# A change to a kernel

A Trainium2 kernel in Tile for eight cores. Each change is traced through the code before it is run; then its result is given, and at the end why.

## The inputs

From the reference program:

~~~python
kernel_name = 'mk_perceiver_d1_seqx_r4_427319'
~~~

The reference program's inputs, by name, type and shape, before any split over the cores:

~~~text
x: bfloat16 [16, 64, 256]
ctx_1024: bfloat16 [16, 1601, 256]
L0_xattn_Wq: bfloat16 [256, 1024]
L0_xattn_Wkv: bfloat16 [256, 2048]
L0_xattn_Wo: bfloat16 [1024, 256]
L0_xattn_ln_g: bfloat16 [256]
L0_xattn_ln_b: bfloat16 [256]
L0_attn_q_heads: bfloat16 [256, 256]
L0_attn_k_heads: bfloat16 [256, 256]
L0_attn_v_heads: bfloat16 [256, 256]
L0_attn_output_proj: bfloat16 [256, 256]
L0_ffn_Wgate: bfloat16 [256, 8]
L0_ffn_bgate: bfloat16 [8]
L0_ffn_W1: bfloat16 [8, 256, 512]
L0_ffn_b1: bfloat16 [8, 512]
L0_ffn_W2: bfloat16 [8, 256, 512]
L0_ffn_b2: bfloat16 [8, 512]
L0_ffn_Wg: bfloat16 [8, 512, 512]
L0_ffn_bg: bfloat16 [8, 512]
L0_ffn_Wl: bfloat16 [8, 512, 512]
L0_ffn_bl: bfloat16 [8, 512]
L0_ffn_W3: bfloat16 [8, 512, 256]
L0_ffn_b3: bfloat16 [8, 256]
~~~

## The kernel

This version passes the check below.

~~~python
import concourse.bass as bass
from contextlib import contextmanager
import concourse.tile as tile
from concourse import mybir
FP32 = mybir.dt.float32
BF16 = mybir.dt.bfloat16
I32 = mybir.dt.int32
ALU = mybir.AluOpType
ACTF = mybir.ActivationFunctionType
RANKS = [list(range(8))]
ALL = ("core_a", "core_b", "hbm")
def input_shard_spec():
    e3 = (ALL, None, None)
    e2 = (ALL, None)
    return {
        "x": e3,
        "ctx_1024": e3,
        "L0_ffn_W1": e3,
        "L0_ffn_W2": e3,
        "L0_ffn_Wg": e3,
        "L0_ffn_Wl": e3,
        "L0_ffn_W3": e3,
        "L0_ffn_b1": e2,
        "L0_ffn_b2": e2,
        "L0_ffn_bg": e2,
        "L0_ffn_bl": e2,
        "L0_ffn_b3": e2,
    }
def kernel(tc, ins, outs):
    nc = tc.nc
    out = outs[0]
    LOOK = 2
    DEN = 1e30
    NK, NT, TAIL, TPAD, EPS = 1601, 13, 65, 80, 1e-5
    with (
        tc.sbuf_pool(name="const", bufs=1) as cp,
        tc.sbuf_pool(name="big", bufs=1) as bp,
        tc.sbuf_pool(name="work", bufs=2) as wp,
        tc.sbuf_pool(name="att", bufs=5) as ap_,
        tc.psum_pool(name="ps_s", bufs=3) as pss,
        tc.psum_pool(name="ps_acc", bufs=1) as psa,
        tc.psum_pool(name="ps_t", bufs=3) as pst,
    ):
        def ps(name):
            return pss.tile([128, 512], FP32, name=name, tag="s")
        def pt(name, dt=FP32):
            return pst.tile([128, 512 if dt == FP32 else 1024], dt, name=name, tag="t")
        zz = cp.tile([128, 512], BF16, name="zz")
        onesc = cp.tile([128, 1], BF16, name="onesc")
        tiny = cp.tile([1, 8], FP32, name="tiny")
        nc.vector.memset(tiny[:], 0.0)
        nc.scalar.activation(tiny[:, 4:8], tiny[:, 0:4], ACTF.Exp)
        nc.vector.memset(zz[:], 0.0)
        xf = cp.tile([128, 256], BF16, name="xf")
        wkv = bp.tile([128, 2, 2048], BF16, name="wkv")
        wq = bp.tile([128, 2, 1024], BF16, name="wq")
        gb = cp.tile([128, 2, 2], BF16, name="gb")
        wkv_d = ins["L0_xattn_Wkv"].rearrange("(h p) n -> p h n", p=128)
        wq_d = ins["L0_xattn_Wq"].rearrange("(h p) n -> p h n", p=128)
        ctx_sb = [bp.tile([128, NT, 256], BF16, name=f"ctx{b}") for b in range(2)]
        xh = [bp.tile([128, NT, 256], BF16, name=f"xh{b}") for b in range(2)]
        xhT = [bp.tile([128, NT, 2, 128], BF16, name=f"xhT{b}") for b in range(2)]
        ctx_d = [ins["ctx_1024"][b, 0:1536, :].rearrange("(p k) d -> p k d", p=128) for b in range(2)]
        def ctx_load(eng, b, k0, k1):
            if k0 < 12:
                eng.dma_start(out=ctx_sb[b][:, k0:min(k1, 12), :], in_=ctx_d[b][:, k0:min(k1, 12), :])
            if k1 == NT:
                eng.dma_start(out=ctx_sb[b][0:TAIL, 12, :], in_=ins["ctx_1024"][b, 1536:NK, :])
        wo = bp.tile([128, 8, 256], BF16, name="wo")
        WA = ("q_heads", "k_heads", "v_heads", "output_proj")
        wa = bp.tile([128, 4, 2, 256], BF16, name="wa")
        waA = bp.tile([128, 4, 2, 2, 128], BF16, name="waA")
        w1 = bp.tile([128, 2, 512], BF16, name="w1")
        w2 = bp.tile([128, 2, 512], BF16, name="w2")
        wg = bp.tile([128, 4, 512], BF16, name="wg")
        wl = bp.tile([128, 4, 512], BF16, name="wl")
        w3 = bp.tile([128, 4, 256], BF16, name="w3")
        fb = cp.tile([128, 4, 4], BF16, name="fb")
        wg9 = cp.tile([128, 2, 9], BF16, name="wg9")
        bg9 = cp.tile([128, 9], BF16, name="bg9")
        b3 = cp.tile([1, 2, 256], BF16, name="b3")
        with tc.manual_schedule(engines={mybir.EngineType.SP}):
            nc.sync.dma_start(out=xf[:], in_=ins["x"].rearrange("b s d -> (b s) d"))
            nc.sync.dma_start(out=wkv[:, :, 0:512], in_=wkv_d[:, :, 0:512])
            ctx_load(nc.sync, 0, 0, 2)
            nc.sync.dma_start(out=wq[:, :, 0:512], in_=wq_d[:, :, 0:512])
            ctx_load(nc.sync, 0, 2, 4)
            nc.sync.dma_start(out=wkv[:, :, 512:1024], in_=wkv_d[:, :, 512:1024])
            nc.sync.dma_start(out=wq[:, :, 512:1024], in_=wq_d[:, :, 512:1024])
            ctx_load(nc.sync, 0, 4, 8)
            nc.sync.dma_start(out=gb[:, 1, :], in_=ins["L0_xattn_ln_b"].rearrange("(h p) -> p h", p=128))
            ctx_load(nc.sync, 0, 8, 13)
            nc.sync.dma_start(out=wkv[:, :, 1024:2048], in_=wkv_d[:, :, 1024:2048])
            ctx_load(nc.sync, 1, 0, 6)
            ctx_load(nc.sync, 1, 6, 13)
            nc.sync.dma_start(out=wo[:], in_=ins["L0_xattn_Wo"].rearrange("(t p) n -> p t n", p=128))
        nc.scalar.dma_start(out=gb[:, 0, :], in_=ins["L0_xattn_ln_g"].rearrange("(h p) -> p h", p=128))
        ident = cp.tile([128, 128], BF16, name="ident")
        mm = cp.tile([128, 2, 256], BF16, name="mm")
        tk = cp.tile([128, 2, 256], BF16, name="tk")
        tv = cp.tile([128, 2, 256], BF16, name="tv")
        cmask = cp.tile([128, 64], BF16, name="cmask")
        cmask8 = cp.tile([128, 8, 64], BF16, name="cmask8")
        keep = cp.tile([128, 8, 64], BF16, name="keep")
        hmask = cp.tile([128, 8, 64], BF16, name="hmask")
        cst = [cp.tile([128, NT, 6], FP32, name=f"cst{b}") for b in range(2)]
        cmv = [cp.tile([128, NT, 2], FP32, name=f"cmv{b}") for b in range(2)]
        crs = [cp.tile([128, NT], FP32, name=f"crs{b}") for b in range(2)]
        gbf = cp.tile([128, 2], FP32, name="gbf")
        mhalf = cp.tile([128, 8], FP32, name="mhalf")
        def warm(n):
            wt = ps("warm")
            for _ in range(n):
                nc.tensor.matmul(wt[:], lhsT=zz[:, 0:128], rhs=zz[:], start=True, stop=True)
        warm(6)
        def rsqrt_ops(dst, var, p, n, tag):
            v = wp.tile([128, n], FP32, name="rv" + tag)
            if tag == "l":
                V = nc.vector
                y = wp.tile([128, n], FP32, name="ry" + tag)
                t = wp.tile([128, n], FP32, name="rt" + tag)
                u = wp.tile([128, n], FP32, name="ru" + tag)
                V.tensor_scalar(out=v[p], in0=var, scalar1=EPS, scalar2=None, op0=ALU.add)
                V.tensor_scalar(out=y[p].bitcast(I32), in0=v[p].bitcast(I32), scalar1=-0.5, scalar2=float(0x5F3759DF), op0=ALU.mult, op1=ALU.add)
                V.scalar_tensor_tensor(out=t[p], in0=y[p], scalar=y[p], in1=v[p], op0=ALU.mult, op1=ALU.mult)
                V.tensor_scalar(out=u[p], in0=t[p], scalar1=0.375, scalar2=-1.25, op0=ALU.mult, op1=ALU.add)
                V.tensor_tensor(out=u[p], in0=u[p], in1=t[p], op=ALU.mult)
                yield V.scalar_tensor_tensor(out=dst, in0=u[p], scalar=1.875, in1=y[p], op0=ALU.add, op1=ALU.mult)
                return
            yield nc.gpsimd.tensor_scalar(out=v[p], in0=var, scalar1=EPS, scalar2=None, op0=ALU.add)
            yield nc.gpsimd.tensor_tensor(out=dst, in0=v[p], in1=mhalf[p, 0:n], op=ALU.pow)
        def layernorm(dst, src, p, tag):
            st = wp.tile([128, 6], FP32, name="st" + tag)
            mv = wp.tile([128, 2], FP32, name="mv" + tag)
            rs = wp.tile([128, 1], FP32, name="rs" + tag)
            nc.vector.bn_stats(st[p], src)
            nc.vector.bn_aggr(mv[p], st[p])
            for _ in rsqrt_ops(rs[p], mv[p, 1:2], p, 1, "l"):
                pass
            nc.vector.tensor_scalar(out=dst, in0=src, scalar1=mv[p, 0:1], scalar2=rs[p], op0=ALU.subtract, op1=ALU.mult)
        def transposes(dst, src, p, nblk, eng):
            n = p.stop - p.start
            t_ = pt("ptr", BF16)
            for i in range(nblk):
                nc.tensor.transpose(t_[:, i * n:(i + 1) * n], src[:, i * 128:(i + 1) * 128], ident[p, p])
            eng(dst, t_[:, 0:nblk * n].rearrange("p (i n) -> p i n", i=nblk))
        def transposes2(dst, src, r, eng):
            t_ = pt("ptr", BF16)
            for i in range(2):
                nc.tensor.transpose(t_[:, i * 128:(i + 1) * 128], src[:, i * 128:(i + 1) * 128], ident[:])
            eng(dst, t_[:, 0:256].rearrange("p (i n) -> p i n", i=2)[:, :, r])
        full = slice(0, 128)
        xn = cp.tile([128, 256], BF16, name="xn")
        xnT = cp.tile([128, 2, 128], BF16, name="xnT")
        qT = cp.tile([128, 2, 8, 64], BF16, name="qT")
        wkT = cp.tile([128, 8, 256], BF16, name="wkT")
        QT = bp.tile([128, 2, 2, 16, 64], BF16, name="QT")
        def wkT_part(j):
            pw = pt("pw")
            for t in range(2):
                for hd in range(2):
                    nc.tensor.matmul(pw[:, t * 256:(t + 1) * 256], lhsT=wkv[:, hd, (2 * j + t) * 128:(2 * j + t + 1) * 128],
                                     rhs=tk[:, hd, :], start=(hd == 0), stop=(hd == 1))
            nc.scalar.copy(wkT[:, 2 * j:2 * j + 2, :], pw[:].rearrange("p (t n) -> p t n", t=2))
        def q_part(b, g, eng=None):
            pq = pt("pq")
            for t in range(4):
                for hd in range(2):
                    nc.tensor.matmul(pq[:, t * 64:(t + 1) * 64], lhsT=wq[:, hd, (4 * g + t) * 128:(4 * g + t + 1) * 128],
                                     rhs=xnT[:, hd, 64 * b:64 * b + 64], start=(hd == 0), stop=(hd == 1))
            dst, src = qT[:, b, 4 * g:4 * g + 4, :], pq[:, 0:256].rearrange("p (t n) -> p t n", t=4)
            if eng:
                eng.tensor_scalar(out=dst, in0=src, scalar1=0.125, scalar2=None, op0=ALU.mult)
            else:
                nc.scalar.activation(dst, src, ACTF.Copy, scale=0.125)
        def q_both():
            pq = pt("pq")
            for t in range(4):
                for hd in range(2):
                    nc.tensor.matmul(pq[:, t * 128:(t + 1) * 128], lhsT=wq[:, hd, (4 + t) * 128:(5 + t) * 128],
                                     rhs=xnT[:, hd, :], start=(hd == 0), stop=(hd == 1))
            for b in range(2):
                nc.scalar.activation(qT[:, b, 4:8, :], pq[:].rearrange("p (t c n) -> p c t n", t=4, c=2)[:, b], ACTF.Copy, scale=0.125)
        def Q_both(par, half):
            pQ = pt("pQ")
            o = 64 * par
            for i in range(4):
                nc.tensor.matmul(pQ[:, i * 128:(i + 1) * 128], lhsT=wkT[o:o + 64, 4 + i, half * 128:half * 128 + 128],
                                 rhs=qT[o:o + 64, :, 4 + i, :], start=True, stop=True)
            for b in range(2):
                dst = QT[:, half, b, 8:16, :].rearrange("p (t two) q -> p two t q", two=2)[:, par]
                nc.scalar.copy(dst, pQ[:].rearrange("p (t c q) -> p c t q", t=4, c=2)[:, b])
        def Q_part(b, g, odd=None):
            for par in range(2):
                pQ = ps("pQ")
                o = 64 * par
                for half in range(2):
                    for i in range(4):
                        nc.tensor.matmul(pQ[:, half * 256 + i * 64:half * 256 + (i + 1) * 64],
                                         lhsT=wkT[o:o + 64, 4 * g + i, half * 128:half * 128 + 128],
                                         rhs=qT[o:o + 64, b, 4 * g + i, :], start=True, stop=True)
                dst = QT[:, :, b, 8 * g:8 * g + 8, :].rearrange("p f (t two) q -> p f two t q", two=2)[:, :, par]
                (odd if odd and par else nc.scalar.copy)(dst, pQ[:].rearrange("p (f t q) -> p f t q", f=2, t=4))
        def stats_ops(b, k0, k1):
            for k in range(k0, k1):
                np_ = 128 if k < 12 else TAIL
                yield nc.vector.bn_stats(cst[b][0:np_, k, :], ctx_sb[b][0:np_, k, :])
            for k in range(k0, k1):
                np_ = 128 if k < 12 else TAIL
                yield nc.vector.bn_aggr(cmv[b][0:np_, k, :], cst[b][0:np_, k, :])
        def chain_ops(b, k0, k1):
            return rsqrt_ops(crs[b][:, k0:k1], cmv[b][:, k0:k1, 1], full, k1 - k0, f"c{k1 - k0}")
        def apply(b, k0, k1):
            for k in range(k0, k1):
                np_ = 128 if k < 12 else TAIL
                nc.vector.tensor_scalar(out=xh[b][0:np_, k, 0:255], in0=ctx_sb[b][0:np_, k, 0:255],
                                        scalar1=cmv[b][0:np_, k, 0:1], scalar2=crs[b][0:np_, k:k + 1],
                                        op0=ALU.subtract, op1=ALU.mult)
        def pe_T(b, k0, k1):
            t_ = pt("ptx", BF16)
            for k in range(k0, k1):
                np_ = 128 if k < 12 else TPAD
                for hd in range(2):
                    c = ((k - k0) * 2 + hd) * 128
                    nc.tensor.transpose(t_[:, c:c + np_], xh[b][0:np_, k, hd * 128:(hd + 1) * 128], ident[0:np_, 0:np_])
            def copy():
                kf = min(k1, 12)
                last = nc.vector.tensor_copy(xhT[b][:, k0:kf, :, :].rearrange("p k h r -> p (k h r)"), t_[:, 0:(kf - k0) * 256])
                if k1 == NT:
                    last = nc.vector.tensor_copy(xhT[b][:, 12, :, 0:TPAD], t_[:, (12 - k0) * 256:(13 - k0) * 256].rearrange("p (h r) -> p h r", h=2)[:, :, 0:TPAD])
                return last
            return copy
        def dma_T(b, k0, k1):
            kf = min(k1, 12)
            nc.sync.dma_start_transpose(
                out=xhT[b][:, k0:kf, :, :].rearrange("p k h r -> p (k h) r"),
                in_=xh[b][:, k0:kf, :].rearrange("p k d -> p (k d)"))
            if k1 == NT:
                nc.sync.dma_start_transpose(out=xhT[b][:, 12, :, 0:TPAD], in_=xh[b][0:TPAD, 12, :])
        done = object()
        def run(*gens):
            gens = list(gens)
            while gens:
                for g in list(gens):
                    if next(g, done) is done:
                        gens.remove(g)
        otms = [cp.tile([128, 4, 64], BF16, name=f"otm{g}") for g in range(2)]
        outT = bp.tile([128, 8, 128], BF16, name="outT")
        UNITS = [(0, 0), (0, 1), (1, 0), (1, 1)]
        OTs = {}
        rcs = cp.tile([128, 32], FP32, name="rcs")
        STEPS = [(u, kt) for u in range(4) for kt in range(NT)]
        ENGS = (mybir.EngineType.PE, mybir.EngineType.Activation, mybir.EngineType.DVE, mybir.EngineType.Pool, mybir.EngineType.SP)
        ats, accs = {}, {}
        bad = cp.tile([1, 1], I32, name="bad")
        def rows(kt):
            return 128 if kt < 12 else TAIL
        def x_scores(i):
            u, kt = STEPS[i]
            b, hh = UNITS[u]
            sp = ps("sp")
            for half in range(2):
                nc.tensor.matmul(sp[0:rows(kt), :], lhsT=xhT[b][:, kt, half, 0:rows(kt)],
                                 rhs=QT[:, half, b, hh * 8:hh * 8 + 8, :].rearrange("p h q -> p (h q)"), start=(half == 0), stop=(half == 1))
            return sp
        def x_exp(i, at):
            m = rows(STEPS[i][1])
            nc.scalar.activation(at[0:m, :], x_scores(i)[0:m, :], ACTF.Exp)
        def x_acc():
            return [psa.tile([128, 512], FP32, name=f"acc{i_}", tag=f"acc{i_}") for i_ in range(2)]
        def x_pv(i, at, acc):
            u, kt = STEPS[i]
            m = rows(kt)
            for half in range(2):
                nc.tensor.matmul(acc[half][:], lhsT=xh[UNITS[u][0]][0:m, kt, half * 128:(half + 1) * 128], rhs=at[0:m, :],
                                 start=(kt == 0), stop=(kt == NT - 1))
        def x_out(acc, OT):
            nc.vector.tensor_copy(OT[0][:], acc[0][:])
            nc.scalar.copy(OT[1][:], acc[1][:])
        def x_max():
            for u in range(4):
                b, hh = UNITS[u]
                mx = wp.tile([128, 512], FP32, name="mx")
                for kt in range(NT):
                    m = rows(kt)
                    sp = x_scores(u * NT + kt)
                    if kt == 0:
                        nc.vector.tensor_copy(mx[:], sp[:])
                    else:
                        nc.vector.tensor_tensor(out=mx[0:m, :], in0=mx[0:m, :], in1=sp[0:m, :], op=ALU.max)
                mrow = wp.tile([1, 512], FP32, name="mrow")
                nc.gpsimd.tensor_reduce(out=mrow[:], in_=mx[:], axis=mybir.AxisListType.C, op=ALU.max)
                nrow = wp.tile([1, 512], BF16, name="nrow")
                nc.vector.tensor_scalar(out=nrow[:], in0=mrow[:], scalar1=-1.0, scalar2=None, op0=ALU.mult)
                nc.gpsimd.dma_start(out=QT[127:128, 1, b, hh * 8:hh * 8 + 8, :].rearrange("p h q -> p (h q)"), in_=nrow[:])
        def main_x(safe=False):
            ops = []
            for i in range(len(STEPS) + LOOK):
                if i < len(STEPS):
                    ops.append((0, i))
                ops.append((1, i - LOOK) if i >= LOOK else None)
            ops = [o for o in ops if o]
            for n in reversed(range(len(ops) - 1)):
                if ops[n][0] == 1 and ops[n][1] > 0 and STEPS[ops[n][1]][1] == 0:
                    ops[n], ops[n + 1] = ops[n + 1], ops[n]
            for kind, i in ops:
                u, kt = STEPS[i]
                if kind == 0:
                    ats[i] = ap_.tile([128, 512], BF16, name="at")
                    x_exp(i, ats[i])
                else:
                    if kt == 0:
                        accs[u] = x_acc()
                    x_pv(i, ats[i], accs[u])
                    if kt == NT - 1:
                        OTs[u] = [wp.tile([128, 512], BF16, name=f"OT{i_}") for i_ in range(2)]
                        x_out(accs[u], OTs[u])
                        start(evac_tail(u, safe), 3)
                yield
        bg = []
        defer = []
        def start(gen, wait=0):
            bg.append([gen, wait])
        def tick():
            for t in list(bg):
                t[1] -= 1
                if t[1] <= 0:
                    w = next(t[0], done)
                    if w is done:
                        bg.remove(t)
                    else:
                        t[1] = w
        def later(n, f):
            defer.append(f if n == 1 else lambda: later(n - 1, f))
        def drive(main, n=None):
            while n is None or n > 0:
                late_ops = defer[:]
                defer.clear()
                fin_ = next(main, done) is done
                if not fin_:
                    tick()
                for f in late_ops:
                    f()
                if fin_:
                    return
                if n is not None:
                    n -= 1
        def flush():
            while bg:
                tick()
        def po_mm(u, g, OT):
            b, hh = UNITS[u]
            r = slice(64 * b, 64 * b + 64)
            po = pt("po")
            for i in range(4):
                h = hh * 8 + g * 4 + i
                for half in range(2):
                    nc.tensor.matmul(po[r, i * 65:(i + 1) * 65], lhsT=OT[half][:, (g * 4 + i) * 64:(g * 4 + i + 1) * 64],
                                     rhs=wv2[:, half, h, :], start=(half == 0), stop=(half == 1))
            po3 = po[r, 0:260].rearrange("p (h e) -> p h e", e=65)
            rc = rcs[:, hh * 8 + g * 4:hh * 8 + g * 4 + 4]
            nc.vector.reciprocal(rc[r].unsqueeze(2), po3[:, :, 64:65])
            otm = otms[g]
            nc.vector.tensor_tensor(out=otm[r], in0=po3[:, :, 0:64], in1=rc[r].unsqueeze(2).to_broadcast([64, 4, 64]), op=ALU.mult)
            return otm
        def po_T(u, g, otm):
            b, hh = UNITS[u]
            r = slice(64 * b, 64 * b + 64)
            t0 = hh * 4 + g * 2
            transposes2(outT[:, t0:t0 + 2, r], otm[:].rearrange("p h e -> p (h e)"), r, nc.vector.tensor_copy)
        def evac_tail(u, safe):
            b, hh = UNITS[u]
            r = slice(64 * b, 64 * b + 64)
            m0 = po_mm(u, 0, OTs[u])
            m1 = po_mm(u, 1, OTs[u])
            if hh == 1:
                py = pt("py")
                for t in range(4):
                    nc.tensor.matmul(py[:, 0:256], lhsT=outT[:, t, :], rhs=wo[:, t, :], start=(t == 0), stop=False)
            yield 3
            po_T(u, 0, m0)
            po_T(u, 1, m1)
            yield 2 - b
            if hh == 1:
                yield from tail(b, py, safe)
        wv2 = bp.tile([128, 2, 16, 65], BF16, name="wv2")
        def wv2_pv(jt, n):
            pv = pt("pv")
            for hd in range(2):
                nc.tensor.matmul(pv[:], lhsT=tv[:, hd, jt * 128:(jt + 1) * 128],
                                 rhs=wkv[:, hd, 1024 + n * 512:1024 + (n + 1) * 512], start=(hd == 0), stop=(hd == 1))
            nc.scalar.copy(wv2[:, jt, 8 * n:8 * n + 8, 0:64], pv[:].rearrange("p (h e) -> p h e", e=64))
        CH = [(0, 1), (1, 2), (2, 3), (3, 4), (4, 6), (6, 8), (8, 10), (10, 13)]
        with tc.manual_schedule(engines={mybir.EngineType.Pool, mybir.EngineType.DVE, mybir.EngineType.PE, mybir.EngineType.Activation}):
            nc.gpsimd.memset(mhalf[:], -0.5)
            nc.gpsimd.memset(ident[:], 1.0)
            nc.gpsimd.affine_select(out=ident[:], in_=ident[:], compare_op=ALU.is_equal, fill=0.0,
                                    base=0, pattern=[[-1, 128]], channel_multiplier=1)
            nc.gpsimd.memset(mm[:, 1, 0:128], 0.0)
            nc.vector.memset(mm[:, 0, 128:256], 0.0)
            nc.vector.tensor_copy(mm[:, 0, 0:128], ident[:])
            nc.vector.tensor_copy(mm[:, 1, 128:256], ident[:])
            nc.gpsimd.affine_select(out=mm[:, 1, :], in_=mm[:, 1, :], compare_op=ALU.not_equal, fill=-1.0,
                                    base=-127, pattern=[[0, 256]], channel_multiplier=1)
            nc.vector.memset(mm[:, :, 255:256], 0.0)
            nc.scalar.copy(gbf[:], gb[:, 0, :])
            for hd in range(2):
                nc.scalar.activation(tk[:, hd, :], mm[:, hd, :], ACTF.Copy, scale=gbf[:, hd:hd + 1])
            for b in range(2):
                nc.gpsimd.memset(xh[b][64:96, 12, :], 0.0)
                nc.gpsimd.memset(xh[b][:, :, 255:256], 1.0)
                nc.gpsimd.memset(cmv[b][:, 12, :], 1.0)
            layernorm(xn[:], xf[:], full, "x")
            wkT_part(0)
            run(stats_ops(0, *CH[0]))
            run(chain_ops(0, *CH[0]))
            transposes(xnT[:], xn[:], full, 2, nc.vector.tensor_copy)
            wkT_part(1)
            st1 = stats_ops(0, *CH[1])
            next(st1)
            q_part(0, 0, nc.vector)
            warm(1)
            run(st1)
            run(chain_ops(0, *CH[1]))
            apply(0, *CH[0])
            Q_part(0, 0)
            pend = pe_T(0, *CH[0])
            wkT_part(2)
            q_both()
            main = main_x()
            def prep0():
                nc.gpsimd.tensor_copy(tv[:], tk[:])
                nc.gpsimd.tensor_copy(tv[:, :, 255:256], gb[:, 1, :].unsqueeze(2))
                nc.gpsimd.memset(wv2[:, :, :, 64:65], 0.0)
                nc.gpsimd.affine_select(out=wv2[:, 1, :, 64:65], in_=wv2[:, 1, :, 64:65], compare_op=ALU.not_equal, fill=1.0,
                                        base=-127, pattern=[[0, 16], [0, 1]], channel_multiplier=1)
                for half in range(2):
                    for par in range(2):
                        Q_both(par, half)
                    yield 3
                for n in range(2):
                    for jt in range(2):
                        wv2_pv(jt, n)
                        yield 2
            def slots(c):
                return sum(2 if k >= LOOK else 1 for k in range(*c))
            for i, c in enumerate(CH):
                if i == 0:
                    continue
                if i + 1 < len(CH):
                    run(stats_ops(0, *CH[i + 1]))
                    run(chain_ops(0, *CH[i + 1]))
                pend()
                apply(0, *c)
                if i == 5:
                    start(prep0(), 4)
                n = slots(CH[i - 1])
                if i == 3:
                    wkT_part(3)
                first = 0 if i < 4 else n // 2
                drive(main, first)
                pend = pe_T(0, *c)
                drive(main, n - first)
            pend()
            for i, nm in enumerate(WA):
                nc.sync.dma_start(out=wa[:, i], in_=ins["L0_attn_" + nm].rearrange("(h p) n -> p h n", p=128))
            for t_, nm in ((w1, "W1"), (w2, "W2"), (wg, "Wg"), (wl, "Wl"), (w3, "W3")):
                nc.sync.dma_start(out=t_[:], in_=ins["L0_ffn_" + nm][0].rearrange("(h p) n -> p h n", p=128))
            waT = {nm: waA[:, i] for i, nm in enumerate(WA)}
            fbf = cp.tile([128, 4, 4], FP32, name="fbf")
            hbg = cp.tile([128, 4], FP32, name="hbg")
            ones1 = cp.tile([1, 128], BF16, name="ones1")
            def ln1():
                for c in ((0, 6), (6, 13)):
                    for k in range(*c):
                        np_ = 128 if k < 12 else TAIL
                        nc.vector.bn_stats(cst[1][0:np_, k, :], ctx_sb[1][0:np_, k, :])
                        nc.vector.bn_aggr(cmv[1][0:np_, k, :], cst[1][0:np_, k, :])
                        yield 1
                    run(chain_ops(1, *c))
                    yield 4
                    for k in range(c[0], c[1]):
                        apply(1, k, k + 1)
                        if k % 2:
                            yield 1
                    dma_T(1, *c)
                nc.sync.dma_start_transpose(out=waA[:].rearrange("p m o i r -> p (m o i) r"), in_=wa[:].rearrange("p m o n -> p (m o n)"))
            def prep1():
                nc.gpsimd.memset(onesc[:], 1.0)
                q_part(1, 0)
                yield 2
                Q_part(1, 0)
                yield 2
                nc.gpsimd.memset(cmask[:], 0.0)
                for b in range(2):
                    r = slice(64 * b, 64 * b + 64)
                    nc.gpsimd.affine_select(out=cmask[r, :], in_=cmask[r, :], compare_op=ALU.is_ge, fill=-30000.0,
                                            base=0, pattern=[[1, 64]], channel_multiplier=-1)
                nc.gpsimd.tensor_copy(cmask8[:], cmask[:].unsqueeze(1).to_broadcast([128, 8, 64]))
                nc.gpsimd.memset(keep[:], 1.0)
                for b in range(2):
                    r = slice(64 * b, 64 * b + 64)
                    nc.gpsimd.affine_select(out=keep[r], in_=keep[r], compare_op=ALU.is_ge, fill=0.0,
                                            base=0, pattern=[[0, 8], [1, 64]], channel_multiplier=-1)
                nc.gpsimd.memset(hmask[:], 1.0)
                nc.gpsimd.affine_select(out=hmask[:], in_=hmask[:], compare_op=ALU.is_ge, fill=0.0,
                                        base=0, pattern=[[-16, 8], [0, 64]], channel_multiplier=1)
                nc.gpsimd.affine_select(out=hmask[:], in_=hmask[:], compare_op=ALU.is_ge, fill=0.0,
                                        base=15, pattern=[[16, 8], [0, 64]], channel_multiplier=-1)
                for i, nm in enumerate(("b1", "b2", "bg", "bl")):
                    nc.gpsimd.dma_start(out=fb[:, i, :], in_=ins["L0_ffn_" + nm][0].rearrange("(h p) -> p h", p=128))
                nc.gpsimd.dma_start(out=wg9[:, :, 0:8], in_=ins["L0_ffn_Wgate"].rearrange("(h p) n -> p h n", p=128))
                nc.gpsimd.dma_start(out=bg9[:, 0:8], in_=ins["L0_ffn_bgate"].rearrange("(o e) -> o e", o=1).to_broadcast([128, 8]))
                nc.gpsimd.dma_start(out=b3[:], in_=ins["L0_ffn_b3"][0:1, :].unsqueeze(1).to_broadcast([1, 2, 256]))
                pid = nc.gpsimd.partition_id()
                nc.gpsimd.dma_start(out=wg9[:, :, 8:9], in_=ins["L0_ffn_Wgate"][:, bass.ds(pid, 1)].rearrange("(h p) n -> p h n", p=128))
                nc.gpsimd.dma_start(out=bg9[:, 8:9], in_=ins["L0_ffn_bgate"][bass.ds(pid, 1)].rearrange("(o e) -> o e", o=1).to_broadcast([128, 1]))
                nc.gpsimd.memset(ones1[:], 2.0)
                nc.gpsimd.tensor_copy(fbf[:], fb[:])
                nc.gpsimd.tensor_scalar(out=hbg[:], in0=fbf[:, 2, :], scalar1=0.5, scalar2=None, op0=ALU.mult)
            x1 = cp.tile([128, 256], FP32, name="x1")
            x2 = cp.tile([128, 256], FP32, name="x2")
            xn1 = cp.tile([128, 256], BF16, name="xn1")
            xn2 = cp.tile([128, 256], BF16, name="xn2")
            va = cp.tile([128, 16, 17], BF16, name="va")
            nc.gpsimd.memset(va[:, :, 16:17], 1.0)
            sa = cp.tile([128, 16, 64], BF16, name="sa")
            rca = rcs[:, 16:32]
            oa = cp.tile([128, 16, 16], BF16, name="oa")
            XW = [128, 132]
            xn2T = [cp.tile([128, XW[b]], BF16, name=f"xn2T{b}") for b in range(2)]
            xall = [bp.tile([128, 8, XW[b]], BF16, name=f"xall{b}") for b in range(2)]
            nc.gpsimd.memset(xn2T[1][:, 128:132], 0.0)
            xn1T = cp.tile([128, 2, 128], BF16, name="xn1T")
            qk = cp.tile([128, 4, 128], BF16, name="qk")
            oaT = cp.tile([128, 2, 128], BF16, name="oaT")
            for t_ in (xn1, xn2, oa, xn1T, qk, oaT, outT, otms[0], otms[1]):
                nc.gpsimd.memset(t_[:], 0.0)
            okt = cp.tile([128, 64], FP32, name="okt")
            def tail(b, py, safe):
                r = slice(64 * b, 64 * b + 64)
                for t in range(4, 8):
                    nc.tensor.matmul(py[:, 0:256], lhsT=outT[:, t, :], rhs=wo[:, t, :], start=False, stop=(t == 7))
                nc.vector.tensor_tensor(out=x1[r], in0=py[r, 0:256], in1=xf[r], op=ALU.add)
                layernorm(xn1[r], x1[r], r, "a")
                yield 6 - b
                transposes2(xn1T[:, :, r], xn1[:], r, nc.vector.tensor_copy)
                yield 1
                pqk = pt("pqk")
                for i, nm in enumerate(("q_heads", "k_heads")):
                    for oh in range(2):
                        c = (i * 2 + oh) * 64
                        for ih in range(2):
                            nc.tensor.matmul(pqk[:, c:c + 64], lhsT=waT[nm][:, oh, ih, :],
                                             rhs=xn1T[:, ih, r], start=(ih == 0), stop=(ih == 1))
                nc.vector.tensor_copy(qk[:, 0:2, r], pqk[:, 0:128].rearrange("p (c n) -> p c n", n=64))
                nc.scalar.copy(qk[:, 2:4, r], pqk[:, 128:256].rearrange("p (c n) -> p c n", n=64))
                qbs = []
                for oh in range(2):
                    qb = wp.tile([128, 8, 64], BF16, name="qb")
                    nc.vector.tensor_tensor(out=qb[:], in0=qk[:, oh, r].unsqueeze(1).to_broadcast([128, 8, 64]), in1=hmask[:], op=ALU.mult)
                    qbs.append(qb)
                pvv = pt("pvv")
                for ih in range(2):
                    nc.tensor.matmul(pvv[:, 0:256], lhsT=xn1T[:, ih, :], rhs=waT["v_heads"][:, :, ih, :], start=(ih == 0), stop=(ih == 1))
                nc.scalar.copy(va[r, :, 0:16], pvv[r, 0:256].rearrange("p (h d) -> p h d", d=16))
                yield 2
                for oh in range(2):
                    def scores(last=True):
                        psc = pt("psc")
                        if safe:
                            nc.tensor.matmul(psc[:], lhsT=ident[:], rhs=cmask8[:].rearrange("p h q -> p (h q)"), start=True, stop=False)
                        nc.tensor.matmul(psc[:], lhsT=qk[:, 2 + oh, :], rhs=qbs[oh][:].rearrange("p h q -> p (h q)"), start=not safe, stop=last)
                        return psc
                    if safe:
                        sc = wp.tile([128, 512], FP32, name="mx")
                        nc.vector.memset(sc[:], -1e30)
                        nc.vector.tensor_copy(sc[r], scores()[r, :])
                        mrow = wp.tile([1, 512], FP32, name="mrow")
                        nc.gpsimd.tensor_reduce(out=mrow[:], in_=sc[:], axis=mybir.AxisListType.C, op=ALU.max)
                        nrow = wp.tile([1, 512], BF16, name="nrow")
                        nc.vector.tensor_scalar(out=nrow[:], in0=mrow[:], scalar1=-0.5, scalar2=None, op0=ALU.mult)
                        psc = scores(False)
                        nc.tensor.matmul(psc[:], lhsT=ones1[:], rhs=nrow[:], start=False, stop=True)
                    else:
                        psc = scores()
                    nc.scalar.activation(sa[r, oh * 8:oh * 8 + 8, :], psc[r, :].rearrange("p (h q) -> p h q", q=64), ACTF.Exp, scale=0.25)
                    if not safe:
                        nc.vector.tensor_tensor(out=sa[r, oh * 8:oh * 8 + 8, :], in0=sa[r, oh * 8:oh * 8 + 8, :], in1=keep[r], op=ALU.mult)
                yield 2
                pav = pt("pav")
                for h in range(16):
                    nc.tensor.matmul(pav[r, h * 17:(h + 1) * 17], lhsT=sa[r, h, :], rhs=va[r, h, :], start=True, stop=True)
                    if h == 7 and b:
                        yield 1
                pav3 = pav[r, 0:272].rearrange("p (h d) -> p h d", d=17)
                nc.vector.reciprocal(rca[r].unsqueeze(2), pav3[:, :, 16:17])
                nc.vector.tensor_tensor(out=oa[r], in0=pav3[:, :, 0:16], in1=rca[r].unsqueeze(2).to_broadcast([64, 16, 16]), op=ALU.mult)
                yield 2
                transposes2(oaT[:, :, r], oa[:].rearrange("p h d -> p (h d)"), r, nc.vector.tensor_copy)
                nc.gpsimd.tensor_scalar(out=okt[r, 0:32], in0=rcs[r], scalar1=1.0 / DEN, scalar2=None, op0=ALU.is_ge)
                nc.gpsimd.tensor_scalar(out=okt[r, 32:64], in0=rcs[r], scalar1=DEN, scalar2=None, op0=ALU.is_le)
                for w in (32, 16, 8, 4, 2, 1):
                    nc.gpsimd.tensor_tensor(out=xn2T[1][r, 128:129] if w == 1 else okt[r, 0:w], in0=okt[r, 0:w], in1=okt[r, w:2 * w], op=ALU.mult)
                yield 1
                pp = pt("pp")
                for ih in range(2):
                    nc.tensor.matmul(pp[:, 0:256], lhsT=oaT[:, ih, :], rhs=waT["output_proj"][:, :, ih, :], start=(ih == 0), stop=(ih == 1))
                nc.vector.tensor_tensor(out=x2[r], in0=pp[r, 0:256], in1=x1[r], op=ALU.add)
                layernorm(xn2[r], x2[r], r, "f")
                yield 6 - b
                transposes2(xn2T[b][:, 0:128].rearrange("p (h f) -> p h f", h=2), xn2[:], r, nc.scalar.copy)
                with tc.collective(replica_groups=RANKS, shared_outs=[xall[b][:]], sems=1) as cc:
                    (recv,) = cc.sems
                    inc = cc.remote_dma_broadcast_einops(xall[b][:], xn2T[b][:], remote_sem=recv, repeat="R p f -> S p R f")
                    cc.wait_inc(recv, inc, acquire=[xall[b][:]])
                yield 1
            wown = [cp.tile([128, 4], FP32, name=f"wown{b}") for b in range(2)]
            ysend = [bp.tile([128, 4, 256], BF16, name=f"ysend{b}") for b in range(2)]
            red = cp.tile([128, 256], BF16, name="red")
            fin = cp.tile([128, 256], BF16, name="fin")
            oall = bp.tile([128, 8, 256], BF16, name="oall")
            outv = out.rearrange("(r b) s d -> b s r d", b=2)
            redo = None
            def gather(b, cc, recv):
                r = slice(64 * b, 64 * b + 64)
                nc.vector.tensor_tensor(out=fin[r], in0=red[r], in1=x2[r], op=ALU.add)
                inc = cc.remote_dma_broadcast_einops(oall[r], fin[r], remote_sem=recv, repeat="R p f -> S p R f")
                cc.wait_inc(recv, inc, acquire=[oall[r]])
            def store(b):
                nc.sync.dma_start(out=outv[b], in_=oall[64 * b:64 * b + 64])
            def xcols(b, ih):
                return xall[b][:, :, ih * 64:ih * 64 + 64].rearrange("p s (i j) -> p i s j", j=16)
            def gate(b):
                xcc = wp.tile([128, 2, 4, 128], BF16, name="xcc")
                for ih in range(2):
                    nc.gpsimd.tensor_copy(xcc[:, ih].rearrange("p i (s j) -> p i s j", j=16), xcols(b, ih))
                yield 8 if b else 10
                pg = pt("pg")
                for i in range(4):
                    for ih in range(2):
                        nc.tensor.matmul(pg[:, i * 9:(i + 1) * 9], lhsT=xcc[:, ih, i, :], rhs=wg9[:, ih, :], start=(ih == 0), stop=(ih == 1))
                if b == 1:
                    nc.tensor.matmul(pg[0:1, 64:72], lhsT=onesc[:], rhs=xall[1][:, :, 128], start=True, stop=True)
                gt = wp.tile([128, 4, 9], FP32, name="gt")
                nc.vector.tensor_tensor(out=gt[:], in0=pg[:, 0:36].rearrange("p (i e) -> p i e", e=9),
                                        in1=bg9[:].unsqueeze(1).to_broadcast([128, 4, 9]), op=ALU.add)
                if b == 1:
                    okc = cp.tile([1, 1], FP32, name="okc")
                    nc.vector.tensor_reduce(out=okc[:], in_=pg[0:1, 64:72], axis=mybir.AxisListType.X, op=ALU.min)
                    nc.vector.tensor_scalar(out=bad[:], in0=okc[:], scalar1=127.5, scalar2=None, op0=ALU.is_lt)
                g8 = wp.tile([128, 4, 8], FP32, name="g8")
                for i in range(4):
                    nc.vector.max(g8[:, i, :], gt[:, i, 0:8])
                dd = wp.tile([128, 2, 4], FP32, name="dd")
                nc.gpsimd.tensor_tensor(out=dd[:, 0, :], in0=gt[:, :, 8], in1=g8[:, :, 0], op=ALU.subtract)
                nc.gpsimd.tensor_tensor(out=dd[:, 1, :], in0=g8[:, :, 1], in1=g8[:, :, 0], op=ALU.subtract)
                yield 4
                ge = wp.tile([128, 2, 4], FP32, name="ge")
                nc.scalar.activation(ge[:], dd[:], ACTF.Exp)
                sel = wp.tile([128, 4], FP32, name="sel")
                nc.vector.tensor_tensor(out=sel[:], in0=gt[:, :, 8], in1=g8[:, :, 1], op=ALU.is_ge)
                nc.gpsimd.tensor_tensor(out=sel[:], in0=sel[:], in1=ge[:, 0, :], op=ALU.mult)
                gs = wp.tile([128, 4], FP32, name="gs")
                nc.gpsimd.tensor_scalar(out=gs[:], in0=ge[:, 1, :], scalar1=2.0, scalar2=2.0, op0=ALU.mult, op1=ALU.add)
                yield 4
                gr = wp.tile([128, 4], FP32, name="gr")
                nc.vector.reciprocal(gr[:], gs[:])
                nc.gpsimd.tensor_tensor(out=wown[b][:], in0=sel[:], in1=gr[:], op=ALU.mult)
            def ffn(b, spare_dve):
                nonlocal redo
                xc = [xcols(b, ih) for ih in range(2)]
                z = wp.tile([128, 4, 512], BF16, name="z")
                o = wp.tile([128, 4, 512], BF16, name="o")
                def y_start(pool):
                    py = [pool("pyy"), pool("pyy")]
                    for p_ in py:
                        nc.tensor.matmul(p_[:], lhsT=ones1[:], rhs=b3[:].rearrange("p i n -> p (i n)"), start=True, stop=False)
                    return py
                if not spare_dve:
                    py = y_start(pt)
                def pair(n):
                    if n % 2:
                        pa, pb = (psa.tile([128, 512], FP32, name=f"facc{i_}", tag=f"acc{i_}") for i_ in range(2))
                    else:
                        pa, pb = ps("pa"), ps("pb")
                    return pa[:], pb[:]
                for ft in range(4):
                    fs = slice(ft * 128, (ft + 1) * 128)
                    pa, pb = pair(ft)
                    for ih in range(2):
                        nc.tensor.matmul(pa, lhsT=w1[:, ih, fs], rhs=xc[ih], start=(ih == 0), stop=(ih == 1))
                    ta = wp.tile([128, 512], BF16, name="ta")
                    nc.scalar.activation(ta[:], pa, ACTF.Identity, bias=fbf[:, 0, ft:ft + 1])
                    yield
                    for ih in range(2):
                        nc.tensor.matmul(pb, lhsT=w2[:, ih, fs], rhs=xc[ih], start=(ih == 0), stop=(ih == 1))
                    if spare_dve:
                        tb = wp.tile([128, 512], BF16, name="tb")
                        nc.scalar.activation(tb[:], pb, ACTF.Identity, bias=fbf[:, 1, ft:ft + 1])
                        nc.gpsimd.tensor_tensor(out=z[:, ft, :], in0=ta[:], in1=tb[:], op=ALU.mult)
                    else:
                        nc.vector.scalar_tensor_tensor(out=z[:, ft, :], in0=pb, scalar=fbf[:, 1, ft:ft + 1], in1=ta[:], op0=ALU.add, op1=ALU.mult)
                    yield
                prs, gps, held = {}, {}, []
                def run_now(f):
                    f()
                def after_a(ft):
                    th = wp.tile([128, 512], BF16, name="th")
                    gg = wp.tile([128, 512], BF16, name="gg")
                    gp = gps[ft] = wp.tile([128, 512], BF16, name=f"gp{ft % 3}")
                    pa = prs[ft][0]
                    def acts():
                        nc.scalar.activation(th[:], pa, ACTF.Tanh, bias=hbg[:, ft:ft + 1], scale=0.5)
                        nc.scalar.activation(gg[:], pa, ACTF.Identity, bias=fbf[:, 2, ft:ft + 1])
                    def prod():
                        nc.vector.scalar_tensor_tensor(out=gp[:], in0=th[:], scalar=1.0, in1=gg[:], op0=ALU.add, op1=ALU.mult)
                    if spare_dve:
                        acts() if ft == 2 else later(1, lambda: (acts(), later(2 if ft == 1 else 1, prod)))
                        if ft == 2:
                            later(1, prod)
                    else:
                        acts()
                        (held.append if ft == 3 else run_now)(prod)
                def after_b(ft):
                    pb = prs[ft][1]
                    if spare_dve:
                        lb = wp.tile([128, 512], BF16, name="lb")
                        nc.scalar.activation(lb[:], pb, ACTF.Identity, bias=fbf[:, 3, ft:ft + 1])
                        op = lambda: nc.gpsimd.tensor_tensor(out=o[:, ft, :], in0=gps[ft][:], in1=lb[:], op=ALU.mult)
                        later(3 if ft == 1 else 2, op)
                    else:
                        for c in ([slice(0, 256), slice(256, 512)] if ft == 3 else [slice(0, 512)]):
                            nc.vector.scalar_tensor_tensor(out=o[:, ft, c], in0=pb[:, c], scalar=fbf[:, 3, ft:ft + 1], in1=gps[ft][:, c], op0=ALU.add, op1=ALU.mult)
                        if ft == 2:
                            held.pop()()
                seq = [(w_, 0, k) for k in range(3) for w_ in range(2)] + [(0, 1, k) for k in range(3)]
                seq += [(0, 0, 3), (1, 0, 3), (0, 1, 3)]
                for w_, ft in ((1, 1), (0, 2), (0, 3), (1, 2), (1, 3)):
                    seq += [(w_, ft, k) for k in range(4)]
                for j, (w_, ft, k) in enumerate(seq):
                    if ft not in prs:
                        prs[ft] = pair(ft)
                    nc.tensor.matmul(prs[ft][w_], lhsT=(wg, wl)[w_][:, k, ft * 128:(ft + 1) * 128], rhs=z[:, k, :], start=(k == 0), stop=(k == 3))
                    if k == 3:
                        (after_a, after_b)[w_](ft)
                    if j % 2:
                        yield
                def y_mm(i, k):
                    dst = py[i // 2][:, (i % 2) * 256:(i % 2) * 256 + 256]
                    nc.tensor.matmul(dst, lhsT=o[:, k, i * 128:(i + 1) * 128], rhs=w3[:, k, :], start=False, stop=(k == 3 and i % 2 == 1))
                if spare_dve:
                    py = y_start(ps)
                if spare_dve:
                    for i in range(4):
                        for k in range(2):
                            y_mm(i, k)
                        if i < 3:
                            yield
                else:
                    for k in range(3):
                        for i in range(4):
                            y_mm(i, k)
                if spare_dve:
                    for i in range(4):
                        y_mm(i, 2)
                yield
                for i in range(4):
                    y_mm(i, 3)
                for i in range(4):
                    src = py[i // 2][:, (i % 2) * 256:(i % 2) * 256 + 256]
                    if spare_dve or i in (2, 3):
                        nc.scalar.activation(ysend[b][:, i, :], src, ACTF.Copy, scale=wown[b][:, i:i + 1])
                    else:
                        nc.vector.tensor_scalar(out=ysend[b][:, i, :], in0=src, scalar1=wown[b][:, i:i + 1], scalar2=None, op0=ALU.mult)
                r = slice(64 * b, 64 * b + 64)
                with tc.collective(replica_groups=RANKS, shared_outs=[red[r]] + ([oall[r]] if b else []), shared_ins=[ysend[b][:]], sems=1 + b) as cc:
                    recv = cc.sems[0]
                    inc = cc.remote_dma_broadcast_einops(red[r], ysend[b][:], remote_sem=recv, reduce="R (S j) i f -> S (i j) f", op=ALU.add)
                    cc.wait_inc(recv, inc, acquire=[red[r]])
                    if b:
                        if redo is None:
                            redo = nc.values_load(bad[0:1, 0:1], engines=ENGS, min_val=0, max_val=1)
                        gather(b, cc, cc.sems[1])
                if b:
                    store(b)
                yield
            def finish(b):
                r = slice(64 * b, 64 * b + 64)
                with tc.collective(replica_groups=RANKS, shared_outs=[oall[r]], sems=1) as cc:
                    gather(b, cc, cc.sems[0])
                store(b)
                yield 1
            start(ln1())
            drive(main, 2 * (CH[-1][1] - CH[-1][0]))
            start(prep1())
            drive(main, 2 * 46 - LOOK - 2 * CH[-1][1])
            start(gate(0))
            drive(main)
            drive(ffn(0, True))
            flush()
            start(finish(0), 16)
            start(gate(1), 2)
            drive(ffn(1, False))
            flush()
            with tc.If(redo != 0, preferred_fallthrough_block=False):
                x_max()
                drive(main_x(True))
                flush()
                for b in range(2):
                    run(gate(b))
                    drive(ffn(b, b == 0))
                    flush()
                    if b == 0:
                        run(finish(b))
~~~

## The check

Each version is built for the chip and then run in the instruction-level simulator with its race detector on. The run must end, and the outputs must be finite and agree with the reference within bounds. A version can fail by a data race, a semaphore race, a deadlock, NaN or inf, wrong values, a read of memory that it has not written, or a refusal by the build. The simulator fills memory that was never written with NaN and refuses most reads of bytes that still belong to an earlier tile. Tile gives a tile its slot at its first write; tiles of one tag take their slots in the order in which the code first writes them, while other ready work may be reordered; a deadlock over slots is found when the kernel is built.

## Change 1, to the kernel above

~~~diff
--- before.py
+++ after.py
@@ -244,7 +244,7 @@
                 for g in list(gens):
                     if next(g, done) is done:
                         gens.remove(g)
-        otms = [cp.tile([128, 4, 64], BF16, name=f"otm{g}") for g in range(2)]
+        otm = cp.tile([128, 4, 64], BF16, name="otm")
         outT = bp.tile([128, 8, 128], BF16, name="outT")
         UNITS = [(0, 0), (0, 1), (1, 0), (1, 1)]
         OTs = {}
@@ -348,38 +348,37 @@
         def flush():
             while bg:
                 tick()
-        def po_mm(u, g, OT):
+        def po_mm(u, OT):
             b, hh = UNITS[u]
-            r = slice(64 * b, 64 * b + 64)
             po = pt("po")
-            for i in range(4):
-                h = hh * 8 + g * 4 + i
+            for t in range(4):
                 for half in range(2):
-                    nc.tensor.matmul(po[r, i * 65:(i + 1) * 65], lhsT=OT[half][:, (g * 4 + i) * 64:(g * 4 + i + 1) * 64],
-                                     rhs=wv2[:, half, h, :], start=(half == 0), stop=(half == 1))
-            po3 = po[r, 0:260].rearrange("p (h e) -> p h e", e=65)
-            rc = rcs[:, hh * 8 + g * 4:hh * 8 + g * 4 + 4]
-            nc.vector.reciprocal(rc[r].unsqueeze(2), po3[:, :, 64:65])
-            otm = otms[g]
-            nc.vector.tensor_tensor(out=otm[r], in0=po3[:, :, 0:64], in1=rc[r].unsqueeze(2).to_broadcast([64, 4, 64]), op=ALU.mult)
-            return otm
-        def po_T(u, g, otm):
+                    for par in range(2):
+                        o = 64 * par
+                        nc.tensor.matmul(po[o:o + 64, t * 65:(t + 1) * 65], lhsT=OT[half][:, (2 * t + par) * 64:(2 * t + par + 1) * 64],
+                                         rhs=wv2[:, half, hh * 8 + 2 * t + par, :], start=(t + half == 0), stop=(t == 3 and half == 1))
+            po3 = po[:, 0:260].rearrange("p (t e) -> p t e", e=65)
+            rc = rcs[:, u * 4:u * 4 + 4]
+            nc.vector.reciprocal(rc.unsqueeze(2), po3[:, :, 64:65])
+            nc.vector.tensor_tensor(out=otm[:], in0=po3[:, :, 0:64], in1=rc.unsqueeze(2).to_broadcast([128, 4, 64]), op=ALU.mult)
+        def po_T(u):
             b, hh = UNITS[u]
-            r = slice(64 * b, 64 * b + 64)
-            t0 = hh * 4 + g * 2
-            transposes2(outT[:, t0:t0 + 2, r], otm[:].rearrange("p h e -> p (h e)"), r, nc.vector.tensor_copy)
+            t_ = pt("ptr", BF16)
+            for t in range(4):
+                for par in range(2):
+                    o = slice(64 * par, 64 * par + 64)
+                    nc.tensor.transpose(t_[o, t * 64:(t + 1) * 64], otm[o, t, :], ident[o, o])
+            nc.vector.tensor_copy(outT[:, hh * 4:hh * 4 + 4, 64 * b:64 * b + 64], t_[:, 0:256].rearrange("p (t q) -> p t q", t=4))
         def evac_tail(u, safe):
             b, hh = UNITS[u]
             r = slice(64 * b, 64 * b + 64)
-            m0 = po_mm(u, 0, OTs[u])
-            m1 = po_mm(u, 1, OTs[u])
+            po_mm(u, OTs[u])
             if hh == 1:
                 py = pt("py")
                 for t in range(4):
                     nc.tensor.matmul(py[:, 0:256], lhsT=outT[:, t, :], rhs=wo[:, t, :], start=(t == 0), stop=False)
             yield 3
-            po_T(u, 0, m0)
-            po_T(u, 1, m1)
+            po_T(u)
             yield 2 - b
             if hh == 1:
                 yield from tail(b, py, safe)
@@ -534,7 +533,7 @@
             xn1T = cp.tile([128, 2, 128], BF16, name="xn1T")
             qk = cp.tile([128, 4, 128], BF16, name="qk")
             oaT = cp.tile([128, 2, 128], BF16, name="oaT")
-            for t_ in (xn1, xn2, oa, xn1T, qk, oaT, outT, otms[0], otms[1]):
+            for t_ in (xn1, xn2, oa, xn1T, qk, oaT, outT):
                 nc.gpsimd.memset(t_[:], 0.0)
             okt = cp.tile([128, 64], FP32, name="okt")
             def tail(b, py, safe):
@@ -598,10 +597,11 @@
                 nc.vector.tensor_tensor(out=oa[r], in0=pav3[:, :, 0:16], in1=rca[r].unsqueeze(2).to_broadcast([64, 16, 16]), op=ALU.mult)
                 yield 2
                 transposes2(oaT[:, :, r], oa[:].rearrange("p h d -> p (h d)"), r, nc.vector.tensor_copy)
-                nc.gpsimd.tensor_scalar(out=okt[r, 0:32], in0=rcs[r], scalar1=1.0 / DEN, scalar2=None, op0=ALU.is_ge)
-                nc.gpsimd.tensor_scalar(out=okt[r, 32:64], in0=rcs[r], scalar1=DEN, scalar2=None, op0=ALU.is_le)
-                for w in (32, 16, 8, 4, 2, 1):
-                    nc.gpsimd.tensor_tensor(out=xn2T[1][r, 128:129] if w == 1 else okt[r, 0:w], in0=okt[r, 0:w], in1=okt[r, w:2 * w], op=ALU.mult)
+                if b:
+                    nc.gpsimd.tensor_scalar(out=okt[:, 0:32], in0=rcs[:], scalar1=1.0 / DEN, scalar2=None, op0=ALU.is_ge)
+                    nc.gpsimd.tensor_scalar(out=okt[:, 32:64], in0=rcs[:], scalar1=DEN, scalar2=None, op0=ALU.is_le)
+                    for w in (32, 16, 8, 4, 2, 1):
+                        nc.gpsimd.tensor_tensor(out=xn2T[1][:, 128:129] if w == 1 else okt[:, 0:w], in0=okt[:, 0:w], in1=okt[:, w:2 * w], op=ALU.mult)
                 yield 1
                 pp = pt("pp")
                 for ih in range(2):
~~~

### Trace

1. The diff, in order.
 - `otms` (two tiles) becomes one `otm`, [128, 4, 64] BF16 in `cp`.
 - `po_mm` loses `g`. One `po` tile (tag "t") per unit now holds four 65-column blocks on both partition halves, with new start/stop flags. `rcs` is indexed by `u * 4`.
 - `po_T` becomes eight 64x64 transposes into one `ptr` tile and one copy to `outT`.
 - `evac_tail` calls each helper once.
 - `otms` leave the memset list.
 - In `tail`, the `okt` chain runs only for `b` = 1, over 128 partitions.

2. Operands of `po_mm`. `lhsT=OT[half][:, (2 * t + par) * 64:...]` is [128, 64], so it contracts over 128 partitions and gives 64 output rows at `po[o:o + 64]`, o = 0 or 64. First trip, t=0 half=0 par=0: OT columns 0:64, head hh*8, columns 0:65. Middle trip, t=2 half=1 par=1: OT columns 320:384, head hh*8+5, rows 64:128, columns 130:195. Last trip, t=3 half=1 par=1: OT columns 448:512, head hh*8+7, columns 195:260. All eight heads are covered once per half. 260 fp32 columns are 1040 bytes, within one 2 KiB bank.

3. Start flags. `start=(t + half == 0)` holds only at t=0, half=0, once for each `par`. Does the start for par=1 clear what par=0 has just begun? The Trainium skill's PSUM page says that a first matmul clears bits over the bank times the quadrants written. Par 0 writes quadrants 0 and 1, par 1 quadrants 2 and 3, so the two groups do not touch each other.

4. Blocks t=1..3 never carry a start. For t=1 half=0 the columns 65:130 had their bits cleared by the t=0 start of the same quadrants. No write to those columns lies in between, so the matmul overwrites stale bank contents and sets the bits; half=1 then adds. The t=0 block adds at half=1 on bits set at half=0. No later start clears a finished partial sum. The values equal the old `start=(half == 0)` form.

5. Concurrency of these matmuls: both `par` values use all 128 rows and differ only in the column tile. Different column tiles may write one bank on disjoint partitions, by the same page's tiling quotation. DVE reads `po3` after all of them by a Tile dependency.

6. The normalisation. `rc = rcs[:, u * 4:u * 4 + 4]` gives columns 0:4, 4:8, 8:12 and 12:16 for u = 0..3. `rca = rcs[:, 16:32]` is not overlapped. `reciprocal` reads po column 64 of each block, [128, 4, 1], with `rc.unsqueeze(2)` of the same shape. The multiply has one PSUM input and one SBUF input on DVE, and its [128, 4, 64] output covers every byte of `otm`. So dropping the `otms` memsets leaves no unwritten read: the transposes read only what that multiply wrote.

7. One `otm` for all units: could unit u+1 overwrite it before the transposes of unit u read it? `po_T(u)` comes three ticks after `po_mm(u)`, while the next unit ends 24 or 26 ops later. Tile also orders the write after the earlier reads. Closed.

8. `po_T` indices. The input `otm[o, t, :]` has partitions 64*par+q and free index d, with `ident[o, o]` on the same partitions, so the identity block is a true 64x64 one. The output is `t_[64*par + d, t*64 + q]`. The copy puts it in `outT[:, hh*4 + t, 64*b + q]`. `wo` is loaded as "(t p) n -> p t n", so row (hh*4+t)*128 + 64*par + d belongs to head 8*hh + 2*t + par. That is the head of step 2. First and last: t=0 par=0 gives columns 0:64, rows 0:64; t=3 par=1 gives columns 192:256, rows 64:128. The copy reads 0:256 on all partitions, all written.

9. The transposes are BF16 into a BF16 PSUM tile. Each output run is 64 elements from an even start, so every pair fills an aligned word. They do not accumulate, so a clear of the bank's bits by one does not harm another.

10. Do the two diagonal tiles collide? par=0 uses rows 0:64 and writes partitions 0:64; par=1 uses rows 64:128 and writes partitions 64:128 of the same bank. They differ in row tile, and the quoted AWS guide warns that different row tiles must not access one bank together. Elsewhere `Q_part` and `Q_both` give each `par` its own PSUM tile, but there both write all 128 output partitions and so share quadrants. Here the quadrants are disjoint. The skill's measured collision from different row tiles is for one bank times one quadrant, and it says different quadrants of a bank can be accessed at the same time. The general guide sentence is not fully answered by that, so a residual risk of a bank conflict remains.

11. `outT` before its first full read. For u=1, `py` reads `outT[:, t, :]` for t=0..3 over 128 columns; columns 64:128 still come from the retained Pool memset. That memset is emitted before `drive(main, 2 * (CH[-1][1] - CH[-1][0]))`. The CH loop drives only the slots of kt 0..9, so unit 0's final `x_pv` comes after the memset. No NaN enters there.

12. Slots of tag "t". Per unit the sequence was po, po, [py], ptr, ptr; now it is po, [py], ptr. `py` stays open until the x1 add in `tail`, with fewer tiles of the tag taken meanwhile, so no new slot cycle appears.

13. The `okt` hunk. At `b` = 1 it reads `rcs[:]` in full. Columns 0:16 come from all four units: `tail(1)` runs inside the evacuation of u=3, after its `po_mm`. Columns 16:32 of rows 0:64 come from `tail(0)`, started at the end of u=1, 26 steps earlier, and needing about twenty ticks. Rows 64:128 come from the `reciprocal` into `rca[r]` just above the chain. Every byte is written.

14. Column 128 of `xn2T[1]` is written on 128 partitions when w is 1. Its reader is the broadcast in `tail(1)`, later in the same generator; no read happens during `tail(0)`, which sends `xn2T[0]`. The earlier memset of 128:132 is on Pool and is ordered before by the tracked write. `gate(1)` sums 128 ones against 127.5, unchanged. The halving chain stays on the same partitions, so no Q7 core reads another core's bytes. The redo path repeats the same order.

15. Weighing. Head mapping, flags, `rcs` columns and initialisation all agree. The riskiest new access is the pair of diagonal transposes into one `ptr` bank; disjoint quadrants from `t_[o, t * 64:(t + 1) * 64]` close it as measured. The next is the block start without its own flag, closed by `start=(t + half == 0)` per quadrant pair. The forecast is a pass, with a bank conflict as the most likely failure.

Verdict before the run: it passes the check (chance of passing: 77 in 100).

### Result

The version passed the check.

## Why change 1 passed

A near version read memory that it had not written, or went out of bounds:

~~~text
concourse.bass_interp.WorkerFailure: Worker process crashed during simulation: 1 (exit code 1), 2 (exit code 1), 3 (exit code 1), 4 (exit code 1), 5 (exit code 1), 6 (exit code 1), 7 (exit code 1), 8 (exit code 1)
Worker 1 raised RuntimeError: Attempt to read data for psum tensor po_699 (id: 50) accessed memory that's potentially conflicting with
- pv_573 (line 47, id: 39)
~~~

From that version to this one:

~~~diff
--- before.py
+++ after.py
@@ -357,5 +357,5 @@
                         o = 64 * par
                         nc.tensor.matmul(po[o:o + 64, t * 65:(t + 1) * 65], lhsT=OT[half][:, (2 * t + par) * 64:(2 * t + par + 1) * 64],
-                                         rhs=wv2[:, half, hh * 8 + 2 * t + par, :], start=(t + half + par == 0), stop=(t == 3 and half == 1 and par == 1))
+                                         rhs=wv2[:, half, hh * 8 + 2 * t + par, :], start=(t + half == 0), stop=(t == 3 and half == 1))
             po3 = po[:, 0:260].rearrange("p (t e) -> p t e", e=65)
             rc = rcs[:, u * 4:u * 4 + 4]
~~~

The easiest place to break was the start flag of `po_mm`, because one `po` tile now holds results on both partition halves. The deciding rule is on the Trainium skill's PSUM page: a `first_mm` matmul clears written-bits over its bank only for the quadrants it writes, and a matmul without it adds wherever a bit is still set.

In this version `start=(t + half == 0)` is true at t=0, half=0 for both values of `par`. The rows `po[0:64]` and `po[64:128]` each get their own clear. The blocks t=1..3 then overwrite on clear bits at half=0 and add at half=1.

The near version had `start=(t + half + par == 0)`, true for `par` 0 only. No matmul of `po` cleared quadrants 2 and 3, so the first write to `po[64:128]` met bits left by an earlier tile of tag "t". The message agrees: tensor `po_699` conflicts with `pv_573`, and `pv` comes from `pt("pv")`, the same tag. The message prints no partition, but `po[0:64]` gets the same start in both versions, so the upper half is the one that the repair changes. The `stop` flag on that line differs too.

`otm` needs no memset, since `out=otm[:]` covers all 128 partitions before the transposes read it.

The trace in hindsight. The forecast was right. Steps 3 and 4 decided it: they find one start per `par` and show that blocks t=1..3 rest on that clear, which is exactly what the near version lacked for `par` = 1.

One claim goes too far: step 15 says that disjoint quadrants close the diagonal transposes "as measured", but the page's clean runs on different quadrants pair two different engines, not two row tiles of TensorE, and step 10 itself leaves a residual risk. The other steps hold. Step 12 only asserts that no slot cycle appears; the passing build bears it out.

Step 10 left open whether the two diagonal transposes conflict in one bank. The result shows that the checker accepts them; on the chip this is not run. The skill page's measured row-tile collision is for one bank and one quadrant, while its quoted guide speaks of the bank alone, so that doubt stays open there.

To carry over. When several matmul groups are merged into one PSUM bank, check that every 32-partition quadrant written gets its own first `start=True` before any flagless matmul there, and that no later start clears a sum still in progress.
